# A change to a kernel

A Trainium2 kernel in raw Bass. Each change is traced through the code before it is run; then its result is given, and at the end why.

## The kernel

This version passes the check below. Parts that the changes do not touch are left out, as marked.

~~~python
from contextlib import ExitStack
import numpy as np
import concourse.bass as bass
from concourse import mybir
F32 = mybir.dt.float32
F16 = mybir.dt.float16
BF16 = mybir.dt.bfloat16
U32 = mybir.dt.uint32
ALU = mybir.AluOpType
ACT = mybir.ActivationFunctionType
AX_X = mybir.AxisListType.X
P = 128
S = 64
H = 16
DH = 8
GT = 4
GW = GT * P
EPS = 1e-5
SCALE = DH ** -0.5
E_N = 8
F_N = 512
FC = F_N // P
KINDS = ("ret", "cross", "self")
RW = P + 2
REGION = 66
SPARE = E_N - 1
TRASH = 2 * (E_N + SPARE) * P
COLS = ["a_bq", "a_bk", "a_bg", "a_gamma", "a_beta", "x_bq", "x_bk", "x_bv", "ones_row", "k_zero",
        *(f"slot{i}" for i in range(8))]
ROWS = ["a_bv", "a_bo", "x_bo", "g1", "b1", "g2", "b2"]
HEAD_ROWS = np.array([(8 * (p // 64) + p % 8) * DH + p // 8 % 8 for p in range(P)])
def shape_constants():
    ident = np.eye(P, dtype=np.float32)
# ... lines 34 to 42 left out
def routing_constants(tiles):
    f = np.float32
    p = np.arange(P)[:, None]
    ids = TRASH + 2 * (np.arange(tiles)[None] * P + p)
# ... lines 47 to 49 left out
    return {"const_ids": ids.astype(f), "const_tri": np.triu(np.ones((P, P), f), 1),
            "const_rev": (E_N - np.arange(E_N, dtype=f))[None], "const_steps": np.arange(tiles, dtype=f)[None] * P,
            "const_blocks": np.arange(2 * tiles + E_N, dtype=f)[None],
            "const_region": np.tile(np.arange(E_N, dtype=f) * REGION * P, 2 * GT)[None], "const_pads": pads,
            "const_rows": np.arange(1, 2 * tiles + E_N, dtype=f)[None] * P}
# ... lines 55 to 57 left out
    def of(self, i):
        return self.sems[i % len(self.sems)]
    def __call__(self, i):
        return self.sems[i % len(self.sems)], max(i // len(self.sems) + 1, 0) * self.inc
def build(nc, x, ctxt, wmats, cols, rows, const_ident, const_masks, const_ids, const_tri, const_rev, const_steps, const_blocks, const_region, const_pads, const_rows, wg, w1, bb1t, w2, bb2, out):
    T_N = x.shape[0] * x.shape[1]
    NT = T_N // P
    NG = NT // GT
    pe, dve, act, pool, sp = nc.tensor, nc.vector, nc.scalar, nc.gpsimd, nc.sync
    ctx = ExitStack()
    in_ctx = [ctx]
    def sb(name, shape, dt=F32):
        return in_ctx[-1].enter_context(nc.sbuf_tensor(name, shape, dt))
    def sems(name, n):
        return [ctx.enter_context(nc.semaphore(f"{name}{r}")) for r in range(n)]
    def count(name, inc=1, turns=1):
        return Count(sems(name, turns), inc)
    xf = x.rearrange("b s d -> (b s) d")
    ctxf = ctxt.rearrange("b s d -> (b s) d")
    outf = out.rearrange("b s d -> (b s) d")
    ident = sb("ident", [P, P])
    ident16 = sb("ident16", [P, P], F16)
    row = sb("row", [P, len(ROWS), P])
    wg_sb = sb("wg_sb", [P, E_N])
    MT = 4
    NS = NT // MT
    U = 2 * NT
    NBLK = U + E_N - 1
    WW = 2 * F_N + FC + P
    W1, W2, B1, B2 = 0, F_N, 2 * F_N, 2 * F_N + FC
    buf = nc.dram_tensor("block_rows", ((E_N * REGION + 1 + SPARE) * P, RW), F32).ap()
    ydst = nc.dram_tensor("expert_rows", (TRASH + 2 * T_N, P), F32).ap()
    wx = sb("wx", [P, E_N, WW])
    ids = sb("ids", [P, NT])
    tri = sb("tri", [P, P])
    rev = sb("rev", [P, E_N])
    steps128 = sb("steps128", [P, NT])
    blocks_row = sb("blocks_row", [P, NBLK + 1])
    rows_at = sb("rows_at", [1, NBLK])
# ... lines 97 to 103 left out
    xs = sb("xs", [P, NT, RW])
# ... lines 105 to 111 left out
    masks_f = sb("masks_f", [P, 3 * S])
    masks_b = sb("masks_b", [P, 2, S], BF16)
    decay, mask_t, mask_s = masks_f[:, 0:S], masks_b[:, 0, :], masks_b[:, 1, :]
    W = sb("W", [P, wmats.shape[0], P])
    col = sb("col", [P, len(COLS)])
    region = sb("region", [1, 2 * GT * E_N])
# ... lines 118 to 141 left out
    st, mv, ve, rstd, nmr = ([[sb(f"{n_}{j}{p}", [P, GT, w_]) for p in range(2)] for j in range(2)]
                             for n_, w_ in (("st", 6), ("mv", 2), ("ve", 1), ("rstd", 1), ("nmr", 1)))
    in_ctx[0] = ctx
    bank = ctx.enter_context(nc.psum_tensor("bank", [P, 8, 512], F32))
# ... lines 146 to 153 stand in the diff
    l_K = count("l_K", 6 * 16, 2)
    l_M = count("l_M", 2 * 16, 2)
    l_x2 = count("l_x2", 16, 4)
    l_rows = count("l_rows", 2 * GT * 16, 2)
    f_xT, f_cT, f_G, f_Q, f_K, f_V, f_mT, f_OT, f_out = (count(f"f_{n}") for n in
                                                         ("xT", "cT", "G", "Q", "K", "V", "mT", "OT", "out"))
# ... lines 160 to 168 stand in the diff
    f_rd, f_O = count("f_rd"), count("f_O")
    def barrier():
        for e in (pe, dve, act, sp):
# ... lines 172 to 186 stand in the diff
        flat = b.ap() if len(b.shape) == 2 else b[tuple([slice(None)] * len(b.shape))].rearrange(f"p {letters} -> p ({letters})")
        engine = (pool, dve)[settings % 2]
        engine.memset(flat, 1.0 if b in Vh else 0.0).then_inc(s_set, 1)
        settings += 1
    pool.memset(minus_half[:, :], -0.5).then_inc(s_set, 1)
    pool.memset(onesb[:, :], 1.0).then_inc(s_set, 1)
# ... lines 193 to 199 stand in the diff
        flat = Kst[p][:, :, :].rearrange("p j t -> p (j t)")
        dve.tensor_scalar(flat, flat, ones_k, None, ALU.add).then_inc(s_set, 1)
    dve.tensor_copy(ident16[:, :], ident[:, :]).then_inc(s_set, 1)
# ... lines 203 to 226 stand in the diff
    END = TILES + 30
    def kind(g):
        return KINDS[g // NG]
    def column(name):
        return col[:, COLS.index(name):COLS.index(name) + 1]
    def brow(name):
        return row[:, ROWS.index(name), :].unsqueeze(1).broadcast_to([P, GT, P])
    def weights_of(g):
        w0 = {"ret": 0, "cross": 5, "self": 9}[kind(g)]
        return {n: W[:, w0 + j, :] for j, n in enumerate("QKVOG") if n != "G" or kind(g) == "ret"}
    def tiles_of(g):
        return xs[:, g % NG * GT:(g % NG + 1) * GT, 0:P]
    def group_rows(ap, g):
        return ap.rearrange("(q t p) d -> q p t d", t=GT, p=P)[g % NG]
    def upper(n):
        return P32[n % 2][:, :].bitcast(BF16)[:, 1::2]
    def softmaxed(g):
        return g - NG
    def routed(g):
        return g - 2 * NG
    def last(g):
# ... lines 248 to 255 stand in the diff
    def sp_stack(g):
        sp.wait_ge(*f_T(GT * (g - 2) + GT - 1))
        sp.wait_ge(*f_ql(g))
        for i in range(2):
            for term, q in enumerate((qh, qh, ql)):
                sp.dma_start(Qz[g % 2][2 * term + i:P:8, i, :, :], q[g % 2][i:P:2, :]).then_inc(l_Q.of(g), 16)
        sp.wait_ge(*f_kl(g))
        for i in range(2):
            for term, k in enumerate((kh, kl, kh)):
                sp.dma_start(Kst[g % 2][2 * term + i:P:8, :, :], k[g % 2][i:P:2, :]).then_inc(l_K.of(g), 16)
    def sp_maxima(g):
        m = softmaxed(g)
        sp.wait_ge(*f_T(GT * (g - 2) + GT - 1))
        sp.wait_ge(*f_mTs(m))
        for i in range(2):
            sp.dma_start(Qz[g % 2][6 + i:P:64, i, :, :], mT[m % 2][8 * i:8 * i + 8, :]).then_inc(l_M.of(m), 16)
    def sp_store(g):
        if kind(g) == "cross":
            sp.wait_ge(*f_y(g))
            sp.dma_start(group_rows(x2, g), tiles_of(g)).then_inc(l_x2.of(g - NG), 16)
    def sp_slot(s):
        g, k = s // GT, s % GT
        if k == 0:
            if begun(g + 1) and kind(g + 1) == "cross":
# ... lines 280 to 289 stand in the diff
            pe.wait_ge(*f_qh(g))
            pe.wait_ge(*f_Kz(softmaxed(g)))
        pe.wait_ge(*f_max(m - 1))
        causal = kind(g) == "self"
        if causal:
            for r in range(2):
                pe.matmul(bank[:, S_BANK + r, :], identb[:, :], mask_s.unsqueeze(1).broadcast_to([P, 8, S]), start=True, stop=False)
        for b in range(2):
            at = t * P + b * S
            for r in range(2):
                i = pe.matmul(bank[64 * b:64 * b + 64, S_BANK + r, :], qh[g % 2][64 * r:64 * r + 64, at:at + S],
                              Kz[g % 2][64 * r:64 * r + 64, :, at:at + S], start=not causal, stop=True)
# ... lines 302 to 307 stand in the diff
            if kind(g) != "ret":
                pe.wait_ge(*l_M(softmaxed(g)))
        pe.wait_ge(*f_P(n - 1))
        causal = kind(g) == "self"
        if causal:
            for r in range(2):
                pe.matmul(bank[:, T_BANK + r, :], identb[:, :], mask_t.unsqueeze(1).broadcast_to([P, 8, S]), start=True, stop=False)
# ... lines 315 to 323 left out
    def pe_sums(n):
# ... lines 325 to 331 left out
        up, lo = upper(n), Plo[n % 2]
# ... lines 333 to 346 left out
    def pe_first(g, k):
        w = weights_of(g)
        source = cT if kind(g) == "cross" else xT
        if k == 0:
            pe.wait_ge(*f_ql(g - 1))
            if kind(g) == "ret":
                pe.wait_ge(*l_x(g))
            else:
                pe.wait_ge(*f_y(g - NG))
# ... lines 356 to 361 stand in the diff
                pe.wait_ge(*l_c(g - NG))
                pe_turn(bankA, cg[g % 2]).then_inc(f_cT.of(g - NG), 1)
        if k == 2:
            if kind(g) == "ret":
                pe.wait_ge(*f_gate(g))
            if kind(g) == "cross":
                pe.wait_ge(*f_cTs(g - NG))
            if kind(g) == "self" and last(g - 6):
# ... lines 370 to 374 left out
    def pe_turn_rows(i):
# ... lines 376 to 382 left out
        pe_turn(bankA, tiles_of(i)).then_inc(f_hT.of(i), 1)
# ... lines 384 to 464 left out
    def act_first(g, k):
# ... lines 466 to 471 left out
        if k == 1 and kd == "ret":
            act.wait_ge(*f_OTg(g - 5))
            act.wait_ge(*f_G(g))
            act.activation(gate[g % 5][:, :], bankA, ACT.Sigmoid, bias=column("a_bg")).then_inc(f_gate.of(g), 1)
        if k == 1 and kd == "cross":
            act.wait_ge(*f_cT(g - NG))
            act.copy(cT[g % 2][:, :], bankA).then_inc(f_cTs.of(g - NG), 1)
        if k == 2:
            act.wait_ge(*l_K(g - 2))
            act.wait_ge(*f_K(g))
            act.activation(kh[g % 2][:, :], bankA, ACT.Identity,
                           bias=column({"ret": "a_bk", "cross": "x_bk", "self": "k_zero"}[kd])).then_inc(f_kh.of(g), 1)
        if k == 3:
# ... lines 485 to 488 left out
            act.activation(qh[g % 2][:, :], bankA, ACT.Identity,
                           bias=column({"ret": "a_bq", "cross": "x_bq", "self": "k_zero"}[kd])).then_inc(f_qh.of(g), 1)
    def act_key_blocks(g, slots):
        m = softmaxed(g)
        if m >= 2:
            act.wait_ge(*f_S(GT * (m - 2) + GT - 1))
        act.wait_ge(*f_kh(g))
        for slot in slots:
# ... lines 497 to 502 stand in the diff
            v = V32[:, :]
        else:
            act.wait_ge(*f_V(g))
            v = bankB
# ... lines 507 to 513 left out
    def act_turned(g):
        act.wait_ge(*f_out(g - 2))
        act.wait_ge(*f_OT(g))
        if kind(g) == "ret":
            act.activation(OT[g % 2][:, :], bankB, ACT.Identity, bias=column("a_beta"), scale=column("a_gamma")).then_inc(f_OTs.of(g), 1)
        else:
            act.activation(OT[g % 2][:, :], bankB, ACT.Identity,
                           bias=column("x_bv" if kind(g) == "cross" else "k_zero")).then_inc(f_OTs.of(g), 1)
# ... lines 522 to 525 left out
    def act_weights(n):
        act.wait_ge(*f_T(n))
        act.wait_ge(*f_PV(n - 2))
        act.activation(P32[n % 2][:, :], bank[:, T_BANK:T_BANK + 2, :].rearrange("p r n -> p (r n)"), ACT.Exp,
                       scale=SCALE).then_inc(f_P.of(n), 1)
    def act_normalise(j, g, v):
        act.wait_ge(*f_nm[j](g))
        for t in range(GT):
            i = act.activation(v[:, t, :], v[:, t, :], ACT.Identity, bias=nmr[j][g % 2][:, t, :], scale=rstd[j][g % 2][:, t, :])
        return i
    def act_slot(s):
# ... lines 537 to 543 left out
        if k == 1 and last(g - 6):
            act_turned_rows(routed(g - 6))
        if begun(g):
            act_first(g, k)
        if NG * GT <= s - LT < TILES:
            act_weights(s - LT)
        if k == 2 and begun(g) and kind(g) != "ret":
            act_key_blocks(g, range(0, 4))
        if k == 3 and begun(g) and kind(g) != "ret":
# ... lines 553 to 559 stand in the diff
        pool.wait_ge(*f_PV(n - 2))
# ... lines 561 to 566 stand in the diff
        pool.tensor_tensor(nmr[j][p][:, :, 0], mv[j][p][:, :, 0], rstd[j][p][:, :, 0], ALU.mult).then_inc(f_nm[j].of(g), 1)
    def pool_dispatch(i, t):
        pool.wait_ge(s_fill, 2 * 16)
        pool.wait_ge(*f_slots(i))
        for c in range(2):
            u = 2 * t + c
            pool.indirect_dma_start(buf[:, :], bass.IndirectOffsetOnAxis(slots[i % 2][:, u:u + 1], 0), xs[:, i * GT + t, :],
                                    None).then_inc(l_rows.of(i), 16)
    def pool_slot(s):
        g, k = s // GT, s % GT
        if k == 1 and begun(g) and kind(g) != "self":
            pool.wait_ge(*f_xT(g))
            pool.tensor_tensor(tiles_of(g), tiles_of(g), brow("a_bo" if kind(g) == "ret" else "x_bo"), ALU.add).then_inc(f_xb.of(g), 1)
# ... lines 580 to 591 stand in the diff
    def dve_maxima(n):
        m = n - NG * GT
        dve.wait_ge(*f_mT(m // GT - 2))
        dve.wait_ge(*f_S(m))
        columns = mx[m // GT % 2][:, n % GT, 0:H].rearrange("p (i r j) -> p r j i", i=2, r=2)
        dve.tensor_reduce(columns, bank[:, S_BANK:S_BANK + 2, :].rearrange("p r (j i k) -> p r j i k", i=2, k=S),
                          AX_X, ALU.max, negate=True).then_inc(f_max.of(m), 1)
    def dve_low(g, ready, slots_free, low, high, bias, done):
        dve.wait_ge(*slots_free)
        dve.wait_ge(*ready(g))
        dve.scalar_tensor_tensor(out=low[g % 2][:, :], in0=bankA, scalar=column(bias), in1=high[g % 2][:, :],
                                 op0=ALU.add, op1=ALU.subtract).then_inc(done.of(g), 1)
    def dve_values(g):
        vh = Vh[g % 3][:, :, :, 0:2 * DH].rearrange("p t c e -> p (t c) e")
        v = bankB
        if kind(g) == "ret":
            dve.wait_ge(*f_V(g))
            dve.tensor_tensor(V32[:, :].rearrange("p (t d) -> p t d", d=P), bankB.rearrange("p (t d) -> p t d", d=P), brow("a_bv"),
                              ALU.add).then_inc(f_V32.of(g), 1)
# ... lines 611 to 620 left out
    def dve_results(n):
# ... lines 622 to 632 left out
        for b in range(2):
            for i2 in range(2):
                half = slice(64 * i2, 64 * i2 + 64)
# ... lines 636 to 642 left out
    def dve_scalars(j, g, v):
        p = g % 2
        dve.wait_ge(*f_nm[j](g - 2))
        for t in range(GT):
            i = dve.bn_stats(st[j][p][:, t, :], v[:, t, :])
        i.then_inc(f_st[j].of(g), 1)
        dve.wait_ge(*f_st[j](g))
# ... lines 650 to 658 stand in the diff
            dve.wait_ge(*l_x2(g - 2 * NG))
        else:
            dve.wait_ge(*f_xb(g))
        dve.tensor_tensor(tiles_of(g), bankB.rearrange("p (t d) -> p t d", d=P), tiles_of(g), ALU.add).then_inc(f_r.of(g), 1)
    def dve_affine(g):
        i = routed(g)
        dve.wait_ge(*f_y(g))
        dve.tensor_tensor(tiles_of(g), tiles_of(g), brow("g1"), ALU.mult).then_inc(f_hg.of(i), 1)
        dve.wait_ge(*f_hg(i))
# ... lines 668 to 674 stand in the diff
    def dve_router(i):
        dve.wait_ge(*f_lg(i))
        if i >= 1:
            last_ = dve.tensor_tensor(places[:, :, :], bankA[:, GT * E_N:3 * GT * E_N].rearrange("p (u e) -> p u e", e=E_N),
                                      chosen[(i - 1) % 2][:, 0:2 * GT, :], ALU.mult)
            last_.then_inc(f_spread.of(i - 1), 1)
        if i < NG:
            last_ = dve.tensor_copy(lg[:, :, :], bankA[:, 0:GT * E_N].rearrange("p (t e) -> p t e", e=E_N))
            last_.then_inc(f_lgs.of(i), 1)
        if i >= 1:
            dve.wait_ge(*l_rows(i - 3))
            dve.wait_ge(*f_spread(i - 1))
            dve.tensor_reduce(place[:, :], places[:, :, :], AX_X, ALU.add).then_inc(f_place.of(i - 1), 1)
            dve.wait_ge(*f_place(i - 1))
            dve.tensor_scalar(slots[(i - 1) % 2][:, :], place[:, :], float(P), None, ALU.add).then_inc(f_slots.of(i - 1), 1)
    def dve_choose(i, c):
        n = 3 + i * (CHOICE) + 6 * c
        tiles = slice(i * GT, (i + 1) * GT)
        src = (lg, lg2)[c]
        best = (xs[:, tiles, P + 1], r2[:, :])[c]
        mine = chosen[i % 2][:, c:2 * GT:2, :]
        dve.tensor_reduce(m12[:, c, tiles], src[:, :, :], AX_X, ALU.max).then_inc(s_choice, 1)
        dve.wait_ge(s_choice, n + 1)
        dve.tensor_tensor(eq[:, :, :], src[:, :, :], m12[:, c, tiles].unsqueeze(2).broadcast_to([P, GT, E_N]),
                          ALU.is_equal).then_inc(s_choice, 1)
        dve.wait_ge(s_choice, n + 2)
        dve.tensor_tensor(pr[:, :, :], eq[:, :, :], rev_b, ALU.mult).then_inc(s_choice, 1)
        dve.wait_ge(s_choice, n + 3)
        dve.tensor_reduce(best, pr[:, :, :], AX_X, ALU.max).then_inc(s_choice, 1)
        dve.wait_ge(s_choice, n + 4)
        dve.tensor_tensor(mine, rev_b, best.unsqueeze(2).broadcast_to([P, GT, E_N]), ALU.is_equal).then_inc(s_choice, 1)
        dve.wait_ge(s_choice, n + 5)
        if c == 0:
            dve.scalar_tensor_tensor(out=lg2[:, :, :], in0=mine, scalar=-1e30, in1=lg[:, :, :],
                                     op0=ALU.mult, op1=ALU.add).then_inc(s_choice, 1)
            dve.wait_ge(s_choice, n + 6)
        else:
            with nc.allow_low_precision(reason="counts of at most 2 * NT, which bfloat16 holds exactly"):
                dve.tensor_reduce(chosen[(i + 1) % 2][:, 2 * GT, :], chosen[i % 2][:, :, :].rearrange("p u e -> p e u"), AX_X,
                                  ALU.add).then_inc(s_choice, 1)
    def dve_slot(s):
# ... lines 716 to 720 left out
        if NG * GT <= s - LS < TILES:
            dve_maxima(s - LS)
        if k == 3 and begun(g):
            dve_low(g, f_qh, l_Q(g - 2), ql, qh, {"ret": "a_bq", "cross": "x_bq", "self": "k_zero"}[kind(g)], f_ql)
        if k == 2 and begun(g):
            dve_low(g, f_kh, l_K(g - 2), kl, kh, {"ret": "a_bk", "cross": "x_bk", "self": "k_zero"}[kind(g)], f_kl)
        if 0 <= s - LT < NG * GT:
# ... lines 728 to 737 stand in the diff
            dve_routing_constants()
        if k == 1 and last(g - 5) and s - LT - 1 < TILES:
            dve_affine(g - 5)
        if k == 1 and (last(g - 6) or last(g - 7)):
            dve_router(routed(g - 6))
        if k == 1 and last(g - 5) and s - LT - 1 >= TILES:
            dve_affine(g - 5)
        if k == 2 and last(g - 6):
# ... lines 746 to 748 left out
    s_table = ctx.enter_context(nc.semaphore("s_table"))
    s_table_pe = ctx.enter_context(nc.semaphore("s_table_pe"))
    def pe_tables():
        pe.wait_ge(s_choice, 3 + CHOICE * NG)
        pe.matmul(bank[0:E_N, 0, 0:1], chosen[NG % 2][:, 2 * GT, :], onesb[:, 0:1], start=True, stop=True).then_inc(s_table_pe, 1)
        pe.wait_ge(s_table, 3)
        pe.matmul(bank[0:E_N, 1, 0:1], tri[0:E_N, 0:E_N], n_blocks[:, :], start=True, stop=True).then_inc(s_table_pe, 1)
# ... lines 756 to 759 left out
        pe.matmul(bank[0:1, 3, 0:NBLK], less[:, :], past[:, 1:], start=False, stop=True).then_inc(s_table_pe, 1)
    def dve_tables():
        dve.wait_ge(s_table_pe, 1)
        dve.tensor_copy(cnt[:, :], bank[0:E_N, 0, 0:1]).then_inc(s_table, 1)
        dve.wait_ge(s_table, 1)
        dve.tensor_scalar(fuller[:, :], steps128[0:E_N, :], cnt[:, :], None, ALU.is_lt).then_inc(s_table, 1)
        dve.wait_ge(s_table, 2)
        dve.tensor_reduce(n_blocks[:, :], fuller[:, :], AX_X, ALU.add).then_inc(s_table, 1)
        dve.wait_ge(s_table, 3)
        dve.scalar_tensor_tensor(out=less[:, :], in0=n_blocks[:, :], scalar=-float(P), in1=cnt[:, :], op0=ALU.mult,
                                 op1=ALU.add).then_inc(s_table, 1)
        dve.tensor_scalar(step[:, :], cnt[:, :], -1.0, float(REGION * P), ALU.mult, ALU.add).then_inc(s_table, 1)
        dve.wait_ge(s_table_pe, 2)
        dve.tensor_tensor(end_block[:, :], bank[0:E_N, 1, 0:1], n_blocks[:, :], ALU.add).then_inc(s_table, 1)
        dve.wait_ge(s_table, 6)
        dve.tensor_scalar(past[:, :], blocks_row[0:E_N, :], end_block[:, :], None, ALU.is_ge).then_inc(s_table, 1)
        dve.wait_ge(s_table_pe, 3)
        dve.tensor_copy(row_of[:, :], bank[0:1, 3, 0:NBLK]).then_inc(s_table, 1)
# ... lines 778 to 789 stand in the diff
            act_slot(s)
            pool_slot(s)
            dve_slot(s)
        for i in range(NG - 4, NG):
            sp.wait_ge(*l_x2(i))
        pe_tables()
        dve_tables()
# ... lines 797 to 804 stand in the diff
        wa = sb("wa", [P, NT])
        wb = sb("wb", [P, NT])
        xrow = [sb(f"xrow{p}", [P, RW]) for p in range(4)]
        ix2 = [sb(f"ix2_{p}", [P, 1], U32) for p in range(4)]
        hTb = [sb(f"hTb{p}", [P, P]) for p in range(2)]
# ... lines 810 to 828 stand in the diff
        def act_shares():
            act.wait_ge(s_dve, 1)
            act.activation(e12[:, :], d12[:, :], ACT.Exp).then_inc(s_act, 1)
        def dve_shares():
            dve.tensor_tensor(d12[:, :], m12[:, 1, :], m12[:, 0, :], ALU.subtract).then_inc(s_dve, 1)
            dve.wait_ge(s_act, 1)
            dve.tensor_scalar(s12[:, :], e12[:, :], 1.0, None, ALU.add).then_inc(s_dve, 1)
            dve.wait_ge(s_dve, 2)
            dve.reciprocal(wa[:, :], s12[:, :]).then_inc(s_dve, 1)
            dve.wait_ge(s_dve, 3)
            dve.tensor_tensor(wb[:, :], wa[:, :], e12[:, :], ALU.mult).then_inc(s_dve, 1)
# ... lines 840 to 846 stand in the diff
            sp.wait_ge(*l_rows(i))
        order = [*range(0, NBLK, 2), *range(1, NBLK, 2)]
        b_ld = count("b_ld", 16, 4)
        b_xT, b_xTs, b_we, b_z, b_g, b_y, b_ix, b_yo = (count(n_) for n_ in
                                                        ("b_xT", "b_xTs", "b_we", "b_z", "b_g", "b_y", "b_ix", "b_yo"))
        b_sc = count("b_sc", 16, 2)
        def sp_expert(s):
            sp.wait_ge(*b_xT(s - 4))
            sp.wait_ge(*b_ix(s - 4))
            first = sp.value_load(row_of[0:1, order[s]:order[s] + 1], min_val=0, max_val=(E_N * REGION + SPARE) * P)
            sp.dma_start(xrow[s % 4][:, :], buf[bass.ds(first, P), :]).then_inc(b_ld.of(s), 16)
        def pe_expert_turn(s):
            pe.wait_ge(*b_ld(s))
            pe.wait_ge(*b_xTs(s - 2))
            pe.transpose(bank[:, s % 2, 0:P], xrow[s % 4][:, 0:P], ident[:, :]).then_inc(b_xT.of(s), 1)
# ... lines 862 to 878 left out
        def act_expert_turned(s):
            act.wait_ge(*b_z(s - 2))
            act.wait_ge(*b_xT(s))
            act.copy(hTb[s % 2][:, :], bank[:, s % 2, 0:P]).then_inc(b_xTs.of(s), 1)
        def act_expert(s):
# ... lines 884 to 886 left out
            for c in range(FC):
                i = act.activation(G[b][:, c, :], bank[:, 2 + p, c * P:(c + 1) * P], ACT.Gelu_apprx_tanh,
                                   bias=we[b][:, B1 + c:B1 + c + 1])
            i.then_inc(b_g.of(s), 1)
        def dve_expert_weights(s):
            e = dve.value_load(expert_of[0:1, order[s]:order[s] + 1], min_val=0, max_val=E_N - 1)
            dve.wait_ge(*b_yo(s - 4))
            dve.wait_ge(*b_y(s - 4))
            dve.wait_ge(*b_g(s - 4))
            dve.tensor_copy(we[s % 4][:, :], wx[:, bass.ds(e, 1), :].rearrange("p o w -> p (o w)")).then_inc(b_we.of(s), 1)
        def dve_expert_out(s):
# ... lines 898 to 900 left out
            dve.tensor_tensor(yo[p][:, :], bank[:, 4 + p, 0:P], we[b][:, B2:B2 + P], ALU.add).then_inc(b_yo.of(s), 1)
        def pool_expert_rows(s):
            pool.wait_ge(*b_ld(s))
            pool.wait_ge(*b_sc(s - 4))
            pool.tensor_scalar(ix2[s % 4][:, :], xrow[s % 4][:, P + 1:P + 2], code[:, order[s]:order[s] + 1], xrow[s % 4][:, P:P + 1],
                               ALU.is_equal, ALU.add).then_inc(b_ix.of(s), 1)
        def pool_expert_out(s):
            pool.wait_ge(*b_ix(s))
# ... lines 909 to 915 stand in the diff
                pool_expert_out(s - 3)
            if s < NBLK:
                sp_expert(s)
# ... lines 919 to 921 left out
                pool_expert_rows(s)
            if 1 <= s <= NBLK:
                pe_expert_in(s - 1)
# ... lines 925 to 1023 stand in the diff
    moe_phase(x2, outf)
    return ctx
def lay_out(inputs):
    a = {k: np.asarray(v) for k, v in inputs.items()}
    A, X, N = (lambda n: a["L0_attn_" + n]), (lambda n: a["L0_xattn_" + n]), (lambda n: a["L0_ffn_" + n])
    ident, masks, ones_row = shape_constants()
    qkv = N("w_qkv")
    wmats = np.stack([A("Wq")[:, HEAD_ROWS], A("Wk")[:, HEAD_ROWS], A("Wv"), A("Wo"), A("Wg"),
                      X("wq_w").T[:, HEAD_ROWS], X("wk_w").T[:, HEAD_ROWS], X("wv_w").T, X("wo_w").T,
                      qkv[:, 0:P][:, HEAD_ROWS], qkv[:, P:2 * P][:, HEAD_ROWS], qkv[:, 2 * P:], N("w_o")])
    cols = np.stack([A("bq")[HEAD_ROWS], A("bk")[HEAD_ROWS], A("bg"), A("gamma"), A("beta"), X("wq_b")[HEAD_ROWS], X("wk_b")[HEAD_ROWS], X("wv_b"),
                     ones_row, np.zeros(P, np.float32), *(np.arange(P) % 8 == i for i in range(8))], 1).astype(np.float32)
    rows = np.stack([A("bv"), A("bo"), X("wo_b"), N("g1"), N("b1"), N("g2"), N("b2")])
# ... lines 1037 to 1051 left out
~~~

## The check

Each version is built for the chip and then run in the instruction-level simulator with its race detector on. The run must end, and the outputs must be finite and agree with the reference within bounds. A version can fail by a data race, a semaphore race, a deadlock, NaN or inf, wrong values, a read of memory that it has not written, or a refusal by the build. The simulator fills memory that was never written with NaN and refuses most reads of bytes that still belong to an earlier tile. The race detector takes semaphore waits and drains, with what follows from them, as order. Queue order serves between TensorE's matmuls and transposes, except in the row-tile case below; on another engine it does not order a compute instruction's write after an earlier compute instruction's read, whatever the distance. It also counts as data races, when nothing orders them, two engines on one PSUM bank and 32-partition quadrant, reads included; two matmuls from different row tiles of one tiling mode into one bank and quadrant; and two Pool instructions in which different Q7 cores both read or both write the same 16 partitions, the cores being counted from each operand's start partition. A wait on an engine's compute instruction covers its earlier compute instructions. Most reads of SBUF or PSUM bytes last written under another tensor's name are refused, padding included.

## Change 1, to the kernel above

~~~diff
--- before.py
+++ after.py
@@ -146,8 +146,8 @@
     S_BANK, T_BANK, PV_BANK = 0, 2, 4
     bankA, bankB = bank[:, 6, :], bank[:, 7, :]
     x2 = nc.dram_tensor("x2_scratch", (T_N, P), F32).ap()
-    s_w, s_fill, s_ld, s_set, s_bar, s_choice = (ctx.enter_context(nc.semaphore(n)) for n in (
-        "s_w", "s_fill", "s_ld", "s_set", "s_bar", "s_choice"))
+    s_w, s_fill, s_set, s_bar, s_choice = (ctx.enter_context(nc.semaphore(n)) for n in (
+        "s_w", "s_fill", "s_set", "s_bar", "s_choice"))
     l_x = count("l_x", 16, NG)
     l_c = count("l_c", 16, 2)
     l_Q = count("l_Q", 6 * 16, 2)
@@ -160,9 +160,9 @@
     f_xTs, f_cTs, f_gate, f_qh, f_kh, f_Vh, f_mTs, f_OTs, f_On, f_y, f_Kz = (count(f"f_{n}") for n in (
         "xTs", "cTs", "gate", "qh", "kh", "Vh", "mTs", "OTs", "On", "y", "Kz"))
     f_ql, f_kl, f_V32, f_Vl, f_r = (count(f"f_{n}") for n in ("ql", "kl", "V32", "Vl", "r"))
-    f_st, f_mv, f_ve = ([count(f"f_{n}{j}") for j in range(2)] for n in ("st", "mv", "ve"))
+    f_st, f_mv = ([count(f"f_{n}{j}") for j in range(2)] for n in ("st", "mv"))
     f_xb, f_OTg = (count(f"f_{n}") for n in ("xb", "OTg"))
-    f_rs, f_nm = ([count(f"f_{n}{j}") for j in range(2)] for n in ("rs", "nm"))
+    f_ve, f_rs, f_nm = ([count(f"f_{n}{j}") for j in range(2)] for n in ("ve", "rs", "nm"))
     f_hT, f_hTs, f_lg, f_hg, f_h, f_lgs, f_spread, f_place, f_slots = (count(f"f_{n}") for n in (
         "hT", "hTs", "lg", "hg", "h", "lgs", "spread", "place", "slots"))
     f_S, f_max, f_T, f_P, f_Pl, f_PV = (count(f"f_{n}") for n in ("S", "max", "T", "P", "Pl", "PV"))
@@ -172,15 +172,23 @@
             e.drain().then_inc(s_bar, 1)
         for e in (pe, dve, act, pool, sp):
             e.wait_ge(s_bar, 4)
-    loads = 0
-    for dst, src in ((ident[:, :], const_ident), (masks_f[:, :], const_masks),
-                     (W[:, :, :], wmats.rearrange("w p n -> p w n")), (col[:, :], cols),
-                     (wg_sb[:, :], wg)):
-        sp.dma_start(dst, src).then_inc(s_ld, 16)
-        loads += 16
-    for n in range(len(ROWS)):
-        sp.dma_start(row[:, n, :], rows[n:n + 1, :].broadcast_to([P, P])).then_inc(s_ld, 16)
-        loads += 16
+    l_ident, l_first, l_col, l_row, l_masks, l_others = (ctx.enter_context(nc.semaphore(n)) for n in (
+        "l_ident", "l_first", "l_col", "l_row", "l_masks", "l_others"))
+    xg = xf.rearrange("(q t p) d -> q p t d", t=GT, p=P)
+    FIRST = 3
+    def sp_rows(q):
+        sp.dma_start(xs[:, q * GT:(q + 1) * GT, 0:P], xg[q]).then_inc(l_x.of(q), 16)
+    by_row = wmats.rearrange("w p n -> p w n")
+    sp.dma_start(ident[:, :], const_ident).then_inc(l_ident, 16)
+    sp_rows(0)
+    sp.dma_start(W[:, 0:5, :], by_row[:, 0:5, :]).then_inc(l_first, 16)
+    sp.dma_start(col[:, :], cols).then_inc(l_col, 16)
+    sp.dma_start(masks_f[:, :], const_masks).then_inc(l_masks, 16)
+    sp.dma_start(row[:, :, :], rows.unsqueeze(0).broadcast_to([P, len(ROWS), P])).then_inc(l_row, 16)
+    for q in range(1, FIRST):
+        sp_rows(q)
+    sp.dma_start(W[:, 5:, :], by_row[:, 5:, :]).then_inc(l_others, 16)
+    sp.dma_start(wg_sb[:, :], wg).then_inc(l_others, 16)
     settings = 0
     for b in [*Qz, *Kst, *mx, *Vh]:
         letters = " ".join("abc"[:len(b.shape) - 1])
@@ -193,7 +201,9 @@
     pool.memset(ones8[:, :], 1.0).then_inc(s_set, 1)
     pool.memset(chosen[0][:, 2 * GT, :], 0.0).then_inc(s_set, 1)
     settings += 4
-    dve.wait_ge(s_ld, loads)
+    dve.wait_ge(l_ident, 16)
+    dve.wait_ge(l_col, 16)
+    dve.wait_ge(l_masks, 16)
     dve.wait_ge(s_set, settings)
     ones_k = col[:, COLS.index("ones_row"):COLS.index("ones_row") + 1]
     for p in range(2):
@@ -203,24 +213,30 @@
     dve.tensor_copy(identb[:, :], ident[:, :]).then_inc(s_set, 1)
     dve.tensor_copy(masks_b[:, :, :].rearrange("p m s -> p (m s)"), masks_f[:, S:]).then_inc(s_set, 1)
     settings += 5
-    for e in (pe, act, pool, dve, sp):
-        e.wait_ge(s_ld, loads)
-        e.wait_ge(s_set, settings)
-    mixture_loads = 16 * (10 + E_N)
+    dve.wait_ge(s_set, settings)
+    dve.wait_ge(l_row, 16)
+    pool.wait_ge(s_set, settings)
+    pool.wait_ge(l_row, 16)
+    act.wait_ge(l_col, 16)
+    pe.wait_ge(l_ident, 16)
     CHOICE = 12
-    def load_mixture():
-        for dst_, src_ in ((wx[:, :, W1:W1 + F_N], w1.rearrange("e d f -> d e f")),
-                           (wx[:, :, B1:B1 + FC], bb1t.rearrange("p (e c) -> p e c", c=FC)),
-                           (wx[:, :, B2:B2 + P], bb2.rearrange("e d -> (e d)").unsqueeze(0).broadcast_to([P, E_N * P])
-                            .rearrange("p (e d) -> p e d", d=P)),
-                           (ids[:, :], const_ids), (tri[:, :], const_tri), (rows_at[:, :], const_rows), (region[:, :], const_region),
-                           (rev[:, :], const_rev.broadcast_to([P, E_N])),
-                           (steps128[:, :], const_steps.broadcast_to([P, NT])),
-                           (blocks_row[:, :], const_blocks.broadcast_to([P, NBLK + 1]))):
-            sp.dma_start(dst_, src_).then_inc(s_w, 16)
-        for e_ in range(E_N):
-            sp.dma_start(wx[:, e_, W2:W2 + F_N].rearrange("f (c d) -> f c d", d=P),
-                         w2[e_].rearrange("(c f) d -> f c d", f=P)).then_inc(s_w, 16)
+    mixture = [(wx[:, :, B1:B1 + FC], bb1t.rearrange("p (e c) -> p e c", c=FC)),
+               (wx[:, :, B2:B2 + P], bb2.rearrange("e d -> (e d)").unsqueeze(0).broadcast_to([P, E_N * P])
+                .rearrange("p (e d) -> p e d", d=P)),
+               (ids[:, :], const_ids), (tri[:, :], const_tri), (rows_at[:, :], const_rows), (region[:, :], const_region),
+               (rev[:, :], const_rev.broadcast_to([P, E_N])),
+               (steps128[:, :], const_steps.broadcast_to([P, NT])),
+               (blocks_row[:, :], const_blocks.broadcast_to([P, NBLK + 1])),
+               (wx[:, :, W1:W1 + F_N], w1.rearrange("e d f -> d e f")),
+               *((wx[:, e_, W2:W2 + F_N].rearrange("f (c d) -> f c d", d=P), w2[e_].rearrange("(c f) d -> f c d", f=P))
+                 for e_ in range(E_N))]
+    def sp_mixture(j):
+        if j < len(mixture):
+            sp.dma_start(*mixture[j]).then_inc(s_w, 16)
+        else:
+            sp.dma_start(buf[(E_N * REGION + 1) * P:, :], const_pads[E_N * P:, :]).then_inc(s_fill, 16)
+        sp.dma_start(buf[0:E_N * REGION * P, :].rearrange("(e r) w -> e r w", e=E_N)[:, 0:P, :],
+                     const_pads[0:E_N * P, :].rearrange("(e p) w -> e p w", p=P)).then_inc(s_fill, 16)
     LS, LT = 5, 10
     GROUPS = 3 * NG
     TILES = GROUPS * GT
@@ -248,8 +264,6 @@
         return 2 * NG <= g < GROUPS
     def begun(g):
         return 0 <= g < GROUPS
-    def sp_load(g):
-        sp.dma_start(tiles_of(g), group_rows(xf, g)).then_inc(l_x.of(g), 16)
     def sp_load_context(g):
         sp.wait_ge(*f_cT(g - NG - 2))
         sp.dma_start(cg[g % 2][:, :, :], group_rows(ctxf, g)).then_inc(l_c.of(g - NG), 16)
@@ -280,10 +294,16 @@
                 sp_load_context(g + 1)
         if k == 1 and begun(g - 2) and kind(g - 2) != "ret":
             sp_maxima(g - 2)
-        if k == 1 and begun(g - 5):
-            sp_store(g - 5)
+        if k == 1 and begun(g - 6):
+            sp_store(g - 6)
         if k == 2 and begun(g - 1):
+            if g == 1:
+                sp.wait_ge(s_set, settings)
             sp_stack(g - 1)
+        if k == 3 and FIRST <= g + FIRST < NG:
+            sp_rows(g + FIRST)
+        if NG <= s <= NG + len(mixture):
+            sp_mixture(s - NG)
     def pe_scores(n):
         g, t, m = n // GT, n % GT, n - NG * GT
         if t == 0:
@@ -302,6 +322,8 @@
         i.then_inc(f_S.of(m), 1)
     def pe_weights(n):
         g, t = n // GT, n % GT
+        if n == 0:
+            pe.wait_ge(s_set, settings)
         if t == 0:
             pe.wait_ge(*l_Q(g))
             pe.wait_ge(*l_K(g))
@@ -356,6 +378,8 @@
             pe_turn(bankA, tiles_of(g)).then_inc(f_xT.of(g), 1)
         if k == 1:
             pe.wait_ge(*f_xTs(g))
+            if g in (0, NG):
+                pe.wait_ge(*((l_others, 32) if g else (l_first, 16)))
             if kind(g) == "ret":
                 pe.matmul(bankA, w["G"], xT[g % 2][:, :], start=True, stop=True).then_inc(f_G.of(g), 1)
             if kind(g) == "cross":
@@ -497,6 +521,8 @@
             i = act.activation(Kz[g % 2][:, slot, :], kh[g % 2][:, :], ACT.Identity, scale=column(f"slot{slot}"))
         return i
     def act_values(g):
+        if g == 0:
+            act.wait_ge(s_set, settings)
         act.wait_ge(*f_PV(GT * (g - 3) + GT - 1))
         if kind(g) == "ret":
             act.wait_ge(*f_V32(g))
@@ -553,7 +579,9 @@
             act_key_blocks(g, range(4, 8)).then_inc(f_Kz.of(softmaxed(g)), 1)
         if k == 0 and begun(g - 4) and kind(g - 4) == "ret":
             act_normalise(0, g - 4, O[g % 2]).then_inc(f_On.of(g - 4), 1)
-        if k == 0 and begun(g - 5):
+        if k == 0 and begun(g - 6) and not last(g - 6):
+            act_normalise(1, g - 6, tiles_of(g - 6)).then_inc(f_y.of(g - 6), 1)
+        if k == 0 and last(g - 5):
             act_normalise(1, g - 5, tiles_of(g - 5)).then_inc(f_y.of(g - 5), 1)
     def pool_low(n):
         pool.wait_ge(*f_P(n))
@@ -561,6 +589,10 @@
         pool.tensor_tensor(Plo[n % 2][:, :], P32[n % 2][:, :], upper(n), ALU.subtract).then_inc(f_Pl.of(n), 1)
     def pool_rescale(j, g):
         p = g % 2
+        pool.wait_ge(*(f_On, f_y)[j](g - 2))
+        pool.wait_ge(*f_mv[j](g))
+        pool.tensor_scalar(ve[j][p][:, :, 0], mv[j][p][:, :, 1], EPS, None, ALU.add).then_inc(f_ve[j].of(g), 1)
+        pool.tensor_scalar(mv[j][p][:, :, 0], mv[j][p][:, :, 0], -1.0, None, ALU.mult)
         pool.wait_ge(*f_ve[j](g))
         pool.tensor_tensor(rstd[j][p][:, :, 0], ve[j][p][:, :, 0], minus_half[:, :], ALU.pow).then_inc(f_rs[j].of(g), 1)
         pool.wait_ge(*f_rs[j](g))
@@ -580,12 +612,14 @@
         if k == 2 and begun(g - 4) and kind(g - 4) == "ret":
             pool.wait_ge(*f_OTs(g - 4))
             pool.tensor_tensor(OT[g % 2][:, :], OT[g % 2][:, :], gate[(g - 4) % 5][:, :], ALU.mult).then_inc(f_OTg.of(g - 4), 1)
-        if k == 0 and begun(g - 4) and kind(g - 4) == "ret":
-            pool_rescale(0, g - 4)
-        if k == 0 and begun(g - 5):
+        if k == 0 and last(g - 5):
             pool_rescale(1, g - 5)
         if 0 <= s - LT < TILES:
             pool_low(s - LT)
+        if k == 3 and begun(g - 3) and kind(g - 3) == "ret":
+            pool_rescale(0, g - 3)
+        if k == 1 and begun(g - 5) and not last(g - 5):
+            pool_rescale(1, g - 5)
         i = routed((s - 2) // GT - 7)
         if 0 <= i < NG:
             pool_dispatch(i, (s - 2) % GT)
@@ -650,9 +684,6 @@
         for t in range(GT):
             i = dve.bn_aggr(mv[j][p][:, t, :], st[j][p][:, t, :])
         i.then_inc(f_mv[j].of(g), 1)
-        dve.wait_ge(*f_mv[j](g))
-        dve.tensor_scalar(ve[j][p][:, :, 0], mv[j][p][:, :, 1], EPS, None, ALU.add)
-        dve.tensor_scalar(mv[j][p][:, :, 0], mv[j][p][:, :, 0], -1.0, None, ALU.mult).then_inc(f_ve[j].of(g), 1)
     def dve_residual(g):
         dve.wait_ge(*f_out(g))
         if kind(g) == "self":
@@ -668,7 +699,7 @@
         dve.tensor_tensor(tiles_of(g), tiles_of(g), brow("b1"), ALU.add).then_inc(f_h.of(i), 1)
     rev_b = rev[:, :].unsqueeze(1).broadcast_to([P, GT, E_N])
     def dve_routing_constants():
-        dve.wait_ge(s_w, mixture_loads)
+        dve.wait_ge(s_w, 16 * len(mixture))
         dve.tensor_copy(trib[:, :], tri[:, :]).then_inc(s_choice, 1)
         dve.tensor_copy(regionb[:, :], region[:, :]).then_inc(s_choice, 1)
         dve.tensor_copy(xs[:, :, P], ids[:, :]).then_inc(s_choice, 1)
@@ -728,10 +759,13 @@
             dve_decayed(s - LT)
         if 0 <= s - LT - 1 < TILES and (s - LT - 1) % 2:
             dve_results(s - LT - 1)
-        if k == 3 and begun(g - 3) and kind(g - 3) == "ret":
+        if k == 2 and begun(g - 3) and kind(g - 3) == "ret":
             dve.wait_ge(*f_O(2 * (g - 3) + 1))
             dve_scalars(0, g - 3, O[(g - 3) % 2])
-        if k == 3 and begun(g - 4):
+        if k == 1 and begun(g - 5) and not last(g - 5):
+            dve.wait_ge(*f_r(g - 5))
+            dve_scalars(1, g - 5, tiles_of(g - 5))
+        if k == 3 and last(g - 4):
             dve.wait_ge(*f_r(g - 4))
             dve_scalars(1, g - 4, tiles_of(g - 4))
         if s == 2 * NG * GT:
@@ -778,12 +812,6 @@
         dve.tensor_scalar(expert_of[:, :], bank[:, 2, 0:NBLK], float(E_N - 1), None, ALU.min).then_inc(s_table, 1)
         dve.tensor_scalar(code[:, :], bank[:, 2, 0:NBLK], -1.0, float(E_N), ALU.mult, ALU.add).then_inc(s_table, 1)
     def attention():
-        for g in range(NG):
-            sp_load(g)
-        load_mixture()
-        sp.dma_start(buf[(E_N * REGION + 1) * P:, :], const_pads[E_N * P:, :]).then_inc(s_fill, 16)
-        sp.dma_start(buf[0:E_N * REGION * P, :].rearrange("(e r) w -> e r w", e=E_N)[:, 0:P, :],
-                     const_pads[0:E_N * P, :].rearrange("(e p) w -> e p w", p=P)).then_inc(s_fill, 16)
         for s in range(END):
             sp_slot(s)
             pe_slot(s)
@@ -797,8 +825,8 @@
         barrier()
     def moe_phase(x_src, dst):
         attention_ctx.close()
-        x_t = [sb(f"x_t{p}", [P, MT, P]) for p in range(2)]
-        y_t = [sb(f"y_t{p}", [P, MT, 2, P]) for p in range(2)]
+        x2b = sb("x2b", [P, NT, P])
+        y_t = [sb(f"y_t{p}", [P, MT, 2, P]) for p in range(3)]
         d12 = sb("d12", [P, NT])
         e12 = sb("e12", [P, NT])
         s12 = sb("s12", [P, NT])
@@ -810,19 +838,12 @@
         we = [sb(f"we{p}", [P, WW]) for p in range(4)]
         G = [sb(f"G{p}", [P, FC, P]) for p in range(4)]
         yo = [sb(f"yo{p}", [P, P]) for p in range(2)]
-        acc = [sb(f"acc{p}", [P, MT, P]) for p in range(2)]
-        t2a = [sb(f"t2a_{p}", [P, MT, P]) for p in range(2)]
-        t1 = [sb(f"t1_{p}", [P, MT, P]) for p in range(2)]
-        t2 = [sb(f"t2_{p}", [P, MT, P]) for p in range(2)]
-        t3 = [sb(f"t3_{p}", [P, MT, P]) for p in range(2)]
-        res = [sb(f"res{p}", [P, MT, P]) for p in range(2)]
-        mst = [sb(f"mst{p}", [P, MT, 6]) for p in range(4)]
-        mmv = [sb(f"mmv{p}", [P, MT, 2]) for p in range(4)]
-        mve = [sb(f"mve{p}", [P, MT]) for p in range(4)]
-        mrs = [sb(f"mrs{p}", [P, MT]) for p in range(4)]
-        nmean = [sb(f"nmean{p}", [P, MT]) for p in range(4)]
-        nmr_m = [sb(f"nmr_m{p}", [P, MT]) for p in range(4)]
-        mh4 = sb("mh4", [P, MT])
+        t1 = [sb(f"t1_{p}", [P, MT, P]) for p in range(3)]
+        t2, t3, res = ([sb(f"{n}_{p}", [P, MT, P]) for p in range(2)] for n in ("t2", "t3", "res"))
+        mst = [sb(f"mst{p}", [P, 2 * MT, 6]) for p in range(2)]
+        mmv = [sb(f"mmv{p}", [P, 2 * MT, 2]) for p in range(2)]
+        mve, mrs, nmr_m = ([sb(f"{n}{p}", [P, 2 * MT]) for p in range(2)] for n in ("mve", "mrs", "nmr_m"))
+        mh8 = sb("mh8", [P, 2 * MT])
         x_by_step = x_src.rearrange("(q t p) d -> q p t d", t=MT, p=P)
         o_by_step = dst.rearrange("(q t p) d -> q p t d", t=MT, p=P)
         s_dve, s_act = (ctx.enter_context(nc.semaphore(n)) for n in ("s_dve", "s_act"))
@@ -840,7 +861,7 @@
             dve.wait_ge(s_dve, 4)
         dve_shares()
         act_shares()
-        pool.memset(mh4[:, :], -0.5).then_inc(s_set, 1)
+        pool.memset(mh8[:, :], -0.5).then_inc(s_set, 1)
         pool.wait_ge(s_table, 10)
         sp.wait_ge(s_table, 10)
         for i in range(NG - 2, NG):
@@ -909,7 +930,19 @@
             pool.wait_ge(*b_yo(s))
             pool.indirect_dma_start(ydst[:, :], bass.IndirectOffsetOnAxis(ix2[s % 4][:, :], 0), yo[s % 2][:, :],
                                     None).then_inc(b_sc.of(s), 16)
+        x_ld = count("x_ld", 16, NS)
+        x_b = count("x_b")
+        def sp_x(q):
+            sp.dma_start(x2b[:, q * MT:(q + 1) * MT, :], x_by_step[q]).then_inc(x_ld.of(q), 16)
+        def pool_x(q):
+            x_q = x2b[:, q * MT:(q + 1) * MT, :]
+            pool.wait_ge(*x_ld(q))
+            pool.tensor_tensor(x_q, x_q, brow("b2"), ALU.add).then_inc(x_b.of(q), 1)
         for s in range(NBLK + 3):
+            if s % 8 == 0 and s // 8 < NS:
+                sp_x(s // 8)
+            if s % 8 == 6 and s // 8 < NS:
+                pool_x(s // 8)
             if s >= 3:
                 pe_expert_out(s - 3)
                 dve_expert_out(s - 3)
@@ -925,99 +958,98 @@
                 act_expert(s - 1)
         for s in range(NBLK - 2, NBLK):
             sp.wait_ge(*b_sc(s))
+        g_ld = count("g_ld", 16, 3)
         g_sto = count("g_sto", 16, 2)
-        g_ld = count("g_ld", 16, 2)
-        g_x = count("g_x", 16, 2)
-        g_half, g_acc, g_t1, g_t2a, g_t2, g_t3, g_res = (count(f"g_{n_}") for n_ in ("half", "acc", "t1", "t2a", "t2", "t3", "res"))
-        g_st, g_mv, g_ve, g_rs, g_pw = ([count(f"g_{w_}{j}") for j in range(2)] for w_ in ("st", "mv", "ve", "rs", "pw"))
+        g_h, g_half, g_acc, g_st, g_mv, g_ve, g_pw, g_rs, g_t1, g_t2, g_t3, g_res = (count(f"g_{n_}") for n_ in (
+            "h", "half", "acc", "st", "mv", "ve", "pw", "rs", "t1", "t2", "t3", "res"))
         y_by_step = ydst[TRASH:, :].rearrange("(q t p c) d -> q p t c d", t=MT, p=P, c=2)
-        def br(name):
-            return row[:, ROWS.index(name), :].unsqueeze(1).broadcast_to([P, MT, P])
+        def acc(s):
+            return bank[:, s % 4, :].rearrange("p (t d) -> p t d", d=P)
+        def halves(q):
+            return (0 if q < NS else MT), (2 * MT if q >= 3 else MT)
         def sp_combine_rows(s):
-            sp.wait_ge(*g_acc(s - 2))
-            sp.dma_start(y_t[s % 2][:, :, :, :], y_by_step[s]).then_inc(g_ld.of(s), 16)
-        def sp_combine_inputs(s):
-            sp.wait_ge(*g_t3(s - 2))
-            sp.dma_start(x_t[s % 2][:, :, :], x_by_step[s]).then_inc(g_x.of(s), 16)
+            sp.wait_ge(*g_acc(s - 3))
+            sp.dma_start(y_t[s % 3][:, :, :, :], y_by_step[s]).then_inc(g_ld.of(s), 16)
+        def sp_combine_store(s):
+            sp.wait_ge(*g_res(s))
+            sp.dma_start(o_by_step[s], res[s % 2][:, :, :]).then_inc(g_sto.of(s), 16)
+        def pe_combine(s):
+            if s == 0:
+                pe.wait_ge(*b_yo(NBLK - 1))
+            pe.wait_ge(*g_t1(s - 4))
+            pe.matmul(acc(s), ident[:, :], xs[:, s * MT:(s + 1) * MT, 0:P], start=True, stop=True).then_inc(g_h.of(s), 1)
         def dve_mix(s):
-            p = s % 2
-            dve.wait_ge(*g_t1(s - 2))
+            dve.wait_ge(*g_h(s))
             dve.wait_ge(*g_ld(s))
+            for c, share, done in ((1, wa, g_half), (0, wb, g_acc)):
+                for t in range(MT):
+                    i = dve.scalar_tensor_tensor(out=acc(s)[:, t, :], in0=y_t[s % 3][:, t, c, :], scalar=share[:, s * MT + t:s * MT + t + 1],
+                                                 in1=acc(s)[:, t, :], op0=ALU.mult, op1=ALU.add)
+                i.then_inc(done.of(s), 1)
+                dve.wait_ge(*done(s))
+        def dve_moments(q):
+            lo, hi = halves(q)
+            dve.wait_ge(*g_rs(q - 2))
+            if q >= 3:
+                dve.wait_ge(*g_t3(q - 3))
+            for u in range(lo, hi):
+                v = acc(q) if u < MT else t3[(q - 3) % 2]
+                i = dve.bn_stats(mst[q % 2][:, u, :], v[:, u % MT, :])
+            i.then_inc(g_st.of(q), 1)
+            dve.wait_ge(*g_st(q))
+            for u in range(lo, hi):
+                i = dve.bn_aggr(mmv[q % 2][:, u, :], mst[q % 2][:, u, :])
+            i.then_inc(g_mv.of(q), 1)
+        def pool_rescale_last(q):
+            lo, hi = halves(q)
+            p = q % 2
+            pool.wait_ge(*g_t1(min(q - 2, NS - 1)))
+            pool.wait_ge(*g_res(q - 5))
+            pool.wait_ge(*g_mv(q))
+            pool.tensor_scalar(mve[p][:, lo:hi], mmv[p][:, lo:hi, 1], EPS, None, ALU.add).then_inc(g_ve.of(q), 1)
+            pool.tensor_scalar(mmv[p][:, lo:hi, 0], mmv[p][:, lo:hi, 0], -1.0, None, ALU.mult)
+            pool.wait_ge(*g_ve(q))
+            pool.tensor_tensor(mrs[p][:, lo:hi], mve[p][:, lo:hi], mh8[:, lo:hi], ALU.pow).then_inc(g_pw.of(q), 1)
+            pool.wait_ge(*g_pw(q))
+            pool.tensor_tensor(nmr_m[p][:, lo:hi], mmv[p][:, lo:hi, 0], mrs[p][:, lo:hi], ALU.mult).then_inc(g_rs.of(q), 1)
+        def pool_affine(s):
+            pool.wait_ge(*g_t1(s))
+            pool.tensor_tensor(t2[s % 2][:, :, :], t1[s % 3][:, :, :], brow("g2"), ALU.mult).then_inc(g_t2.of(s), 1)
+            pool.wait_ge(*x_b(s))
+            pool.wait_ge(*g_res(s - 2))
+            pool.wait_ge(*g_t2(s))
+            pool.tensor_tensor(t3[s % 2][:, :, :], t2[s % 2][:, :, :], x2b[:, s * MT:(s + 1) * MT, :], ALU.add).then_inc(g_t3.of(s), 1)
+        def act_normed(q, j, o, v):
             for t in range(MT):
-                i = dve.scalar_tensor_tensor(out=acc[p][:, t, :], in0=y_t[p][:, t, 1, :], scalar=wa[:, s * MT + t:s * MT + t + 1],
-                                             in1=xs[:, s * MT + t, 0:P], op0=ALU.mult, op1=ALU.add)
-            i.then_inc(g_half.of(s), 1)
-            dve.wait_ge(*g_half(s))
-            for t in range(MT):
-                i = dve.scalar_tensor_tensor(out=acc[p][:, t, :], in0=y_t[p][:, t, 0, :], scalar=wb[:, s * MT + t:s * MT + t + 1],
-                                             in1=acc[p][:, t, :], op0=ALU.mult, op1=ALU.add)
-            i.then_inc(g_acc.of(s), 1)
-        def dve_last_residual(s):
-            p = s % 2
-            dve.wait_ge(*g_x(s))
-            dve.wait_ge(*g_t2(s))
-            dve.wait_ge(*g_res(s - 2))
-            dve.tensor_tensor(t3[p][:, :, :], t2[p][:, :, :], x_t[p][:, :, :], ALU.add).then_inc(g_t3.of(s), 1)
-        def dve_moments(s, j, v, ready):
-            w = 2 * j + s % 2
-            dve.wait_ge(*ready(s))
-            for t in range(MT):
-                i = dve.bn_stats(mst[w][:, t, :], v[:, t, :])
-            i.then_inc(g_st[j].of(s), 1)
-            dve.wait_ge(*g_st[j](s))
-            for t in range(MT):
-                i = dve.bn_aggr(mmv[w][:, t, :], mst[w][:, t, :])
-            i.then_inc(g_mv[j].of(s), 1)
-            dve.wait_ge(*g_rs[j](s - 2))
-            dve.wait_ge(*g_mv[j](s))
-            dve.tensor_scalar(mve[w][:, :], mmv[w][:, :, 1], EPS, None, ALU.add)
-            dve.tensor_scalar(nmean[w][:, :], mmv[w][:, :, 0], -1.0, None, ALU.mult).then_inc(g_ve[j].of(s), 1)
-        def pool_rescale_last(s, j):
-            w = 2 * j + s % 2
-            pool.wait_ge(*(g_t1, g_res)[j](s - 2))
-            pool.wait_ge(*g_ve[j](s))
-            pool.tensor_tensor(mrs[w][:, :], mve[w][:, :], mh4[:, :], ALU.pow).then_inc(g_pw[j].of(s), 1)
-            pool.wait_ge(*g_pw[j](s))
-            pool.tensor_tensor(nmr_m[w][:, :], nmean[w][:, :], mrs[w][:, :], ALU.mult).then_inc(g_rs[j].of(s), 1)
-        def pool_affine(s):
-            p = s % 2
-            pool.wait_ge(*g_t1(s))
-            pool.tensor_tensor(t2a[p][:, :, :], t1[p][:, :, :], br("g2"), ALU.mult).then_inc(g_t2a.of(s), 1)
-            pool.wait_ge(*g_t3(s - 2))
-            pool.wait_ge(*g_t2a(s))
-            pool.tensor_tensor(t2[p][:, :, :], t2a[p][:, :, :], br("b2"), ALU.add).then_inc(g_t2.of(s), 1)
-        def act_normed(s, j, o, v):
-            w = 2 * j + s % 2
-            act.wait_ge(*g_rs[j](s))
-            for t in range(MT):
-                i = act.activation(o[:, t, :], v[:, t, :], ACT.Identity, bias=nmr_m[w][:, t:t + 1], scale=mrs[w][:, t:t + 1])
+                u = j * MT + t
+                i = act.activation(o[:, t, :], v[:, t, :], ACT.Identity, bias=nmr_m[q % 2][:, u:u + 1], scale=mrs[q % 2][:, u:u + 1])
             return i
-        def act_first_norm(s):
-            act.wait_ge(*g_t2a(s - 2))
-            act_normed(s, 0, t1[s % 2], acc[s % 2]).then_inc(g_t1.of(s), 1)
-        def act_last_norm(s):
-            act.wait_ge(*g_sto(s - 2))
-            act_normed(s, 1, res[s % 2], t3[s % 2]).then_inc(g_res.of(s), 1)
-            act.wait_ge(*g_res(s))
-            act.dma_start(o_by_step[s], res[s % 2][:, :, :]).then_inc(g_sto.of(s), 16)
-        for s in range(NS + 3):
-            if s < NS:
-                sp_combine_rows(s)
-                dve_mix(s)
-            if 1 <= s <= NS:
-                sp_combine_inputs(s - 1)
-                act_first_norm(s - 1)
-                pool_affine(s - 1)
-            if 2 <= s <= NS + 1:
-                dve_last_residual(s - 2)
-            if s < NS:
-                dve_moments(s, 0, acc[s % 2], g_acc)
-                pool_rescale_last(s, 0)
-            if 2 <= s <= NS + 1:
-                dve_moments(s - 2, 1, t3[s % 2], g_t3)
-                pool_rescale_last(s - 2, 1)
-            if s >= 3:
-                act_last_norm(s - 3)
+        def act_first_norm(q):
+            act.wait_ge(*g_t2(q - 3))
+            act.wait_ge(*g_rs(q))
+            act_normed(q, 0, t1[q % 3], acc(q)).then_inc(g_t1.of(q), 1)
+        def act_last_norm(q):
+            act.wait_ge(*g_sto(q - 5))
+            act.wait_ge(*g_rs(q))
+            act_normed(q, 1, res[(q - 3) % 2], t3[(q - 3) % 2]).then_inc(g_res.of(q - 3), 1)
+        for q in range(2):
+            sp_combine_rows(q)
+        for q in range(NS + 3):
+            if q + 2 < NS:
+                sp_combine_rows(q + 2)
+            if q < NS:
+                pe_combine(q)
+                dve_mix(q)
+            if 2 <= q < NS + 2:
+                pool_affine(q - 2)
+            if q < NS or q >= 3:
+                dve_moments(q)
+                pool_rescale_last(q)
+            if q < NS:
+                act_first_norm(q)
+            if q >= 3:
+                act_last_norm(q)
+                sp_combine_store(q - 3)
         for s in range(NS - 2, NS):
             sp.wait_ge(*g_sto(s))
     attention()
~~~

### Trace

1. Hunks in order.
   - Semaphores: `s_ld` goes; `l_ident`, `l_first`, `l_col`, `l_row`, `l_masks` and `l_others` come.
   - Startup DMAs are split. `sp_rows` loads groups 0 to 2 of `xs`, and `W` comes in two parts.
   - Startup waits are narrowed per engine, with later ones in `sp_slot`, `pe_weights`, `pe_first` and `act_values`.
   - `load_mixture` becomes the list `mixture` and `sp_mixture(j)`, touching `wx`, the constants, `s_w`, `buf` and `s_fill`.
   - `sp_slot`: stores move to g-6, `sp_rows(g + FIRST)` runs at k 3, `sp_mixture(s - NG)` once per slot.
   - `ve` and the negated mean move from DVE to Pool; normalisation slots shift.
   - `attention()` loses its up-front loads and fills.
   - The last phase gains `x2b`, accumulates in PSUM banks 0-3 through `acc(s)`, and merges the two norms into `halves(q)`.

2. Startup loads. Does each first reader wait? DVE waits `l_ident`, `l_col`, `l_masks`, then `l_row`; Pool waits `l_row`; ACT waits `l_col`; PE waits `l_ident`. PE's first weight use has `pe.wait_ge(*((l_others, 32) if g else (l_first, 16)))`, at g=0 for `W[:, 0:5]` and at g=NG for the rest plus `wg_sb`, whose two DMAs give 32. `identb` and the masks come under `s_set`, which PE waits on at n == 0. These close.

3. Row loads. REGION is 66, and two choices per token with a leading block per expert suggest NG = 16, though the input shape is not printed. `FIRST <= g + FIRST < NG` gives g=0..12, so q=3..15, and startup gave q=0..2. Each has its own semaphore of `l_x` (NG turns), and PE waits `l_x(g)`. Every group is loaded once. Closed.

4. `sp_mixture`. The list has ten entries before the expert weights, plus E_N = 8, so 18. The DVE wait `16 * len(mixture)` is 288, equal to the old `16 * (10 + E_N)`. Calls run for `NG <= s <= NG + len(mixture)`, so j=0..18, nineteen calls. What does each call issue? The body is:
   - `if j < len(mixture):` one DMA on `s_w`;
   - `else:` the spare-block fill `buf[(E_N * REGION + 1) * P:, :]` on `s_fill`;
   - then, at the indentation of the `if` itself, `sp.dma_start(buf[0:E_N * REGION * P, :]...[:, 0:P, :], const_pads[0:E_N * P, :]...).then_inc(s_fill, 16)`.

   The last statement is in neither branch. It runs at j=0, at j=1, and so on to j=18. The old `attention()` ran it once.

5. Trips by hand.
   - j=0: mixture[0], then the pad fill; `s_fill` heads to 16.
   - j=1: mixture[1], then the same pad fill, over the same rows 0:P of each of eight expert regions; 32.
   - j=9: the tenth pad fill; 160.
   - j=18: the spare fill and the nineteenth pad fill, so 20 increments of 16, 320.

   Is anything between fill 0 and fill 1 an order? SP has no wait on `s_fill` anywhere printed. The waits in `sp_slot` concern `f_T`, `f_ql`, `f_kl`, `f_mTs`, `f_y`, `f_cT` and `s_set`, all increments of compute engines. None of them is reached between fill 0 and fill 1: with NG = 16 these are slots 16 and 17, k=0 and k=1 of g=4, where `sp_slot` loads no context, calls no `sp_maxima` and no `sp_store`; the one printed wait on `s_fill` is in `pool_dispatch`. Both DMAs are issued by SP. The Trainium skill's page on DMA says two DMAs through the same engine and queue are not ordered, because writes can still be outstanding when the next descriptor completes; the completion semaphore is the only order. So fills 0 and 1 are two unordered writes to the same DRAM bytes. The bytes written are equal, but the check counts accesses rather than values.

6. Consequence at the consumer. `pool_dispatch` has `pool.wait_ge(s_fill, 2 * 16)`. Originally 32 was the sum of exactly two DMAs. Now 32 can be reached by any mix of twenty DMAs' increments, before the spare fill at j=18. That is also a wait that different increments can meet, and the spare fill is no longer proven complete. The first dispatch has `(s - 2) // GT - 7 = 2 * NG`, so s = 158 with NG = 16; the repeated fills start at s=17, long before.

7. Norm statistics on Pool. `ve` is written with `f_ve`, `mv[:, :, 0]` is negated without an increment, `pow` increments `f_rs`, and Pool waits `f_rs` before reading `mv`; that wait covers the earlier negation. Rewriting `rstd` and `nmr` is guarded by `(f_On, f_y)[j](g - 2)`. DVE's rewrite of `mv` waits `f_nm[j](g - 2)`. Closed.

8. Order of `f_y` at the change to last groups. At G=2NG+5, k=0, ACT normalises 2NG-1 (g-6), then 2NG (g-5); at 2NG+6 only 2NG+1. DVE does 2NG-1 at G=2NG+4, k=1 and 2NG at k=3. Pool does 2NG-1 at k=1 of 2NG+4 and 2NG at k=0 of 2NG+5. Counts ascend and no wait points forward. `dve_scalars(0, g-3)` at k=2 needs tile 4g-9, which `dve_results` handles at s=4g+2, the same slot and earlier. Closed.

9. Last phase. PE's `acc(s)` write waits `b_yo(NBLK - 1)` and then `g_t1(s - 4)`, so bank s%4 is free. DVE takes `g_h`, and ACT takes `g_rs`, which follows DVE's reads of that bank. All of these operands in PSUM are fp32 and belong to TensorE, DVE or ACT; Pool's operands are all SBUF. `y_t` rows wait `g_acc(s - 3)`, three buffers. `halves(q)` gives 0:4 for q<3, 0:8 up to NS-1 and 4:8 after; `t3[(q - 3) % 2]` is guarded by `g_t3(q - 3)`. `mh8` is written on Pool long before, and Pool's waits on `b_ix` cover it. Closed.

10. Space. `x2b` adds 32 KiB per partition, `y_t` 4 and `t1` 2, against 12 KiB of removed `acc`, `t2a` and `x_t`. The full total has omitted lines; the large printed items, `wx` 36,992 B, `xs` 33,280 B and `we` 18,496 B among them, leave wide room under about 208 KiB.

11. Weighing. The unguarded repeat of the pad fill is certain: nineteen DMAs write one DRAM region, the first two with no SP wait between them, met first at slot NG+1. The ambiguous `s_fill` wait comes much later, at the first dispatch. The values would probably survive, but the detector is expected to stop on overlapping unordered DRAM writes, so a data race is forecast, with a semaphore race as the next likeliest report.

Verdict before the run: it fails with a data race (chance of passing: 8 in 100).

### Result

The version failed with a data race.

~~~text
RaceCondition: Single-core race (core 0)
WRITE(block_rows) without proper synchronization with prior op WRITE(block_rows) that updates s_fill to 16, but this WRITE only waited on s_fill >= 0. Both are SDMA packets (numbered per (queue, engine) ring, over the whole run, in the order their producers registered them): prior is packets on HWDGE queue of SP (qSPDynamicHW) engines 0,1,2,3,4,5,6,7 (#51 on engine 0); current is packets on HWDGE queue of SP (qSPDynamicHW) engines 0,1,2,3,4,5,6,7 (#53 on engine 0): same ring (engine 0), but no packet from #51 up to (not including) #53 carries DMB or WB, and a bit on the later packet itself ord [cut]
Prior Instruction I-736 :  SP DMACopy out=[dt.float32@block_rows_set:[[1098240, 8], [8320, 2], [1, 8320]]] in=[dt.float32@const_pads_set:[[16640, 8], [8320, 2], [1, 8320]]] queue=qSPDynamicHW mode=Copy oob_is_err=True cce_op=AluOpType.bypass single_packet=False ant_dge_precooked=False  update:S[s_fill]+=16
Current Instruction I-838 :  SP DMACopy out=[dt.float32@block_rows_set:[[1098240, 8], [8320, 2], [1, 8320]]] in=[dt.float32@const_pads_set:[[16640, 8], [8320, 2], [1, 8320]]] queue=qSPDynamicHW mode=Copy oob_is_err=True cce_op=AluOpType.bypass single_packet=False ant_dge_precooked=False  update:S[s_fill]+=16
~~~

## Trying a fix

Steps 4 and 5 found it: I-736 and I-838 are both the pad fill, each adding 16 to `s_fill`, with packets #51 and #53 sharing engine 0's ring. The statement after the `if` in `sp_mixture` belongs inside its `else`, which also restores step 6's total of 32.

~~~diff
--- before.py
+++ after.py
@@ -236,6 +236,6 @@
         else:
             sp.dma_start(buf[(E_N * REGION + 1) * P:, :], const_pads[E_N * P:, :]).then_inc(s_fill, 16)
-        sp.dma_start(buf[0:E_N * REGION * P, :].rearrange("(e r) w -> e r w", e=E_N)[:, 0:P, :],
-                     const_pads[0:E_N * P, :].rearrange("(e p) w -> e p w", p=P)).then_inc(s_fill, 16)
+            sp.dma_start(buf[0:E_N * REGION * P, :].rearrange("(e r) w -> e r w", e=E_N)[:, 0:P, :],
+                         const_pads[0:E_N * P, :].rearrange("(e p) w -> e p w", p=P)).then_inc(s_fill, 16)
     LS, LT = 5, 10
     GROUPS = 3 * NG
~~~

Both fills now run once, at j=18, over disjoint rows of `buf`, so `s_fill` ends at exactly 32 and the wait in `pool_dispatch` needs both. With NG = 16 they are issued at s=34, well before the first dispatch at s=158. No tensor or semaphore is added. The remaining risk is a second fault in the shifted normalisation slots or the rebuilt last phase, which the first run may not have reached; the printed waits there close on recounting. Chance of passing: 85 in 100.

The patched version passed the check.

The run confirms that the misplaced pad fill was the fault that the check stopped on, and that no second one hid behind it. The patch cures the fault for the check (the patched version was not run on a chip). It adds no wait and gives up no part of the change: the fills stay spread out of the start of `attention()`, with both in the slot of j=18. The other hunks passed only together, so none is proven alone.

## Why change 1 failed

The deciding rule comes from the message and from the Trainium skill's page on DMA: one ring does not order a write after an earlier write; a wait on the completion semaphore does. Before the change no such wait was needed, since each fill was issued once and the two cover disjoint rows. The repeated fills write equal constant bytes, many slots before the first dispatch, so a chip's data would not change.

On a chip. Only the checker objects to this; by the code and the pages no harm to the result on a chip follows (not run).

The trace in hindsight. Steps 4 and 5 decided it, and both hold: the statement in neither branch, and no SP wait on `s_fill` between its repeats. NG = 16 in step 3 was inferred, since the input shape is not printed; the fault does not depend on it. The result confirms that identical bytes do not excuse the overlap. The ambiguous wait of step 6 is gone from the patched version, where two increments remain. Its pass also bears out, for the check, the closures of steps 7 to 10, including the space estimate that rested on omitted lines.

To carry over. When one-off DMAs are moved into a helper called once per slot, check by indentation how often each statement runs, and recount the total of its semaphore against the constant that the consumer waits for.
